# A change to a kernel

A Trainium2 kernel in raw Bass. Each change is traced through the code before it is run; then its result is given, and at the end why.

## The inputs

From the reference program:

~~~python
kernel_name = 'mk_recurrent_d1_jaxref_r8_0c49fc'
~~~

The reference program's inputs, by name, type and shape:

~~~text
L0_attn_x: float32 [2, 512, 512]
L0_attn_wq_a: float32 [192, 512]
L0_attn_q_norm_w: float32 [192]
L0_attn_wq_b: float32 [6144, 192]
L0_attn_wkv_a: float32 [128, 512]
L0_attn_kv_norm_w: float32 [64]
L0_attn_wkv_b: float32 [8192, 64]
L0_attn_wo: float32 [512, 4096]
L0_ffn_W_base: float32 [512, 512]
L0_ffn_b_base: float32 [512]
L0_ffn_W_router: float32 [8, 512]
L0_ffn_lora_A: float32 [8, 16, 512]
L0_ffn_lora_B: float32 [8, 512, 16]
~~~

## The kernel

This version passes the check below. Parts that the changes do not touch are left out, as marked.

~~~python
import concourse.bass as bass
from concourse import mybir
from contextlib import ExitStack
f32 = mybir.dt.float32
f32r = mybir.dt.float32r
f16 = mybir.dt.float16
bf16 = mybir.dt.bfloat16
u32 = mybir.dt.uint32
ALU = mybir.AluOpType
ACT = mybir.ActivationFunctionType
AX = mybir.AxisListType
P = 128
B, S, D = 2, 512, 512
NT = B * S // P
KD = D // P
NH, NOPE, ROPE, VD = 32, 128, 64, 128
QL, KL = 192, 64
NE, R = 8, 16
EPS_LN, EPS_RMS = 1e-5, 1e-6
LORA_SCALE = 32.0 / 16.0
NQ = S // P
HP = 2
NP = NH // HP
GP = 2
NI = NP // GP
UPI = GP * B * HP
NU = NI * UPI
SPI = UPI * NQ
NN = NU * NQ
OPI = GP * B
NO = NI * OPI
C1 = QL + KL + ROPE + NE * R + NE
cQ, cC, cK, cH, cL = 0, QL, QL + KL, QL + KL + ROPE, QL + KL + ROPE + NE * R
PS = 1024.0
MASKED = -1e37
CONSTS = 13
SWAP = [i ^ 1 for i in range(32)]
wQ = 0
wR = wQ + HP * 256
wK = wR + 2 * HP * ROPE
WAF = wK + HP * KL
wV = 0
wO = wV + HP * KL
WMF = wO + HP * D
def fillers(it, s):
    pair, uu, qt = it * GP + s // 16, (s % 16) // 4, s % 4
    out = []
    if qt == 0 and UPI * it + s // 4 + 2 < NU:
        out.append(("q", UPI * it + s // 4 + 2))
    if uu == 0 and qt == 1 and pair + 1 < NP:
        out.append(("A", pair + 1))
    if s % 8 == 3 and OPI * it + s // 8 >= 1:
        out.append(("OT", OPI * it + s // 8 - 1))
    if s in (2, 3) and it == 0:
        out.append(("HT", s - 2))
    if s in OUT_STEPS:
        out.append(("out", NT * (it - 1) + OUT_STEPS.index(s)) if it else ("ffn", OUT_STEPS.index(s)))
    if s in M_STEPS:
        out.append(("M", GP * it + M_STEPS.index(s)))
    return out
OUT_STEPS = [5, 6, 9, 10, 13, 14, 15, 18]
M_STEPS = [22, 26]
START = [("A", 0), ("q", 0), ("q", 1)]
DRAIN = [("OT", NO - 1)] + [("out", NT * (NI - 1) + t) for t in range(NT)]
RING = {}
for _item in START + [i for it in range(NI) for s in range(SPI) for i in fillers(it, s)] + DRAIN:
    RING[_item] = len(RING)
RPI = sum(len(fillers(1, s)) for s in range(SPI))
def W(it, value, rate):
    return value if isinstance(it, int) else it * rate + (value - rate)
def attention_kernel(nc, x, w1, wb, lbt, wp, qw, kvw, bb, cosq, sinq, cosk, sink, identd, maskd, identbd,
                     iotad, out):
    ctx = ExitStack()
    with ctx:
        def sb(name, shape, dt=f32):
            return ctx.enter_context(nc.sbuf_tensor(name, shape, dt))
        def sem(name):
            return ctx.enter_context(nc.semaphore(name))
        bank = [ctx.enter_context(nc.psum_tensor(f"bank{i}", [P, 512], f32)) for i in range(8)]
# ... lines 80 to 83 left out
        CQ = sb("CQ", [P, S])
        SQ = sb("SQ", [P, S])
        CK = sb("CK", [P, NQ, ROPE])
        SK = sb("SK", [P, NQ, ROPE])
# ... lines 88 to 99 left out
        WA = [Wbuf[:, i * WAF:(i + 1) * WAF] for i in range(2)]
        WM = [Wbuf[:, 2 * WAF + i * WMF:2 * WAF + (i + 1) * WMF] for i in range(2)]
        with ExitStack() as early:
            wbh, wbl = (early.enter_context(nc.sbuf_tensor(n, [P, KD, D], f32r)) for n in ("wbh", "wbl"))
# ... lines 104 to 109 left out
        QWl = [sb(f"QWl{i}", [P, 2, HP, P], f32r) for i in range(2)]
        q32 = [sb(f"q32_{i}", [P, S]) for i in range(2)]
        qs = [sb(f"qs{i}", [P, S]) for i in range(2)]
        nmax = sb("nmax", [P, 8])
        sums = sb("sums", [P, 4, NQ * HP])
        rinv = sb("rinv", [P, 2, NQ * HP])
        s_x = [sem(f"x{t}") for t in range(NT)]
        s_const, s_w1d, s_wbd = sem("constants_loaded"), sem("w1_loaded"), sem("wb_loaded")
        s_wa = [sem(f"query_weights{i}_loaded") for i in range(2)]
        s_wm = [sem(f"merge_weights{i}_loaded") for i in range(2)]
        s_wh, s_wl = sem("weights_high"), sem("weights_low")
        s_dv, s_sq = sem("vector_chain"), sem("sqrt_done")
        s_rms = sem("rms_done")
        s_varq = sem("variance_ready")
        s_xn, s_xt, s_xh, s_xl = sem("xn_ready"), sem("xT_psum"), sem("xT_high"), sem("xT_low")
        s_pr, s_prc = sem("proj_psum"), sem("proj_copied")
        s_id, s_cf, s_qn, s_qd, s_kc, s_ch = (sem("identity_loaded"), sem("latents_normed"), sem("qn_ready"),
                                              sem("qn_doubled"), sem("kc_ready"), sem("latents_high"))
        s_ms = sem("mean_squares_ready")
        s_qk, s_qkh, s_qkl = sem("kcqn_psum"), sem("kcqn_high"), sem("kcqn_low")
        s_pool = sem("gpsimd_chain")
        s_ed, s_ex = sem("router_gap_ready"), sem("router_exp")
        s_hw, s_wt = sem("lora_hidden_ready"), sem("expert_weights_ready")
        s_sig, s_g = sem("sigmoid_ready"), sem("gate_ready")
        s_full, s_drained = sem("filler_psum"), sem("filler_drained")
        s_hi = sem("filler_high")
        s_wrh, s_wr = sem("rope_weights_high"), sem("rope_weights_split")
        s_qv, s_qa, s_qh, s_ql = sem("q_sin"), sem("q_roped"), sem("q_high"), sem("q_low")
        s_S, s_max, s_exp = sem("scores"), sem("row_max"), sem("row_exp")
        s_T, s_ph, s_pl = sem("probsT"), sem("probsT_high"), sem("probsT_low")
        s_PV, s_ri, s_o = sem("latent_out"), sem("row_sums_inverted"), sem("latent_out_normed")
        s_acc, s_acc0 = sem("acc_added"), sem("acc_zeroed")
        s_fin, s_fm, s_fx, s_xr, s_out = (sem("attn_out_final"), sem("gated"), sem("residual_added"),
                                          sem("x_reloaded"), sem("stored"))
        def unit_of(n):
            return n // NQ
        start_ctx = ExitStack()
        def st(name, shape, dt=f32):
            return start_ctx.enter_context(nc.sbuf_tensor(name, shape, dt))
# ... lines 149 to 175 left out
        osb = [sb(f"osb{i}", [P, NQ, P]) for i in range(2)]
        OTh, OTl = sb("OTh", [P, GP, B * S], f32r), sb("OTl", [P, GP, B * S], f32r)
        Mh, Ml = sb("Mh", [P, GP, D], f32r), sb("Ml", [P, GP, D], f32r)
        block = ctx.enter_context(nc.Block())
        x_t = x.rearrange("b (q p) d -> p (b q) d", p=P)
# ... lines 181 to 183 left out
        def _(sp):
            for t in range(NT):
                if t >= 4:
                    sp.wait_ge(s_xn, t - 3)
                sp.dma_start(xin[t % 4][:, :], x_t[:, t, :]).then_inc(s_x[t], 16)
                if t == 1:
                    sp.dma_start(w1raw, w1).then_inc(s_w1d, 16)
                if t == 3:
                    sp.dma_start(wbraw, wb).then_inc(s_wbd, 16)
            def load(it, p, pair, which):
                if which == 0:
                    sp.dma_start(WA[p % 2], wp[pair, :, 0:WAF]).then_inc(s_wa[p % 2], 16)
                else:
                    sp.dma_start(WM[p % 2], wp[pair, :, WAF:WAF + WMF]).then_inc(s_wm[p % 2], 16)
            sp.wait_ge(s_wl, 1)
            load(0, 0, 0, 0)
            load(0, 1, 1, 0)
            sp.wait_ge(s_wl, 2)
            load(0, 0, 0, 1)
            load(0, 1, 1, 1)
            sp.wait_ge(s_drained, RING["A", 0] + 1)
            sp.wait_ge(s_wr, 1)
            load(0, 2, 2, 0)
            def loads(it, k):
                for j in range(GP):
                    p = GP * k + j + 1
                    if p + 2 < NP:
                        nxt = p + 2 if isinstance(it, int) else sp.snap(it * GP + (j + 3))
                        sp.wait_ge(s_drained, W(it, RING["A", p] + 1, RPI))
                        sp.wait_ge(s_wr, W(it, p + 1, GP))
                        load(it, p, nxt, 0)
                for j in range(GP):
                    p = GP * k + j
                    if p + 2 < NP:
                        nxt = p + 2 if isinstance(it, int) else sp.snap(it * GP + (j + 2))
                        sp.wait_ge(s_drained, W(it, RING["M", p] + 1, RPI))
                        load(it, p, nxt, 1)
            loads(0, 0)
            with sp.Fori(1, NI - 2) as i:
                loads(i, 1)
            loads(NI - 2, NI - 2)
            loads(NI - 1, NI - 1)
            sp.wait_ge(s_drained, RING["M", NP - 1] + 1)
            sp.dma_start(Wbuf[:, :].rearrange("p (t d) -> p t d", t=NT), x_t).then_inc(s_xr, 16)
            for t in range(NT):
                sp.wait_ge(s_fx, t + 1)
                sp.dma_start(out_t[:, t, :], acc[:, t, :]).then_inc(s_out, 16)
            sp.wait_ge(s_out, 16 * NT)
        @block.tensor
        def _(pe):
            pe.wait_ge(s_id, 16)
            three = ((0, 0), (0, 1), (1, 0))
            def x_transposes(t):
                pe.wait_ge(s_xn, t + 1)
                if t >= 2:
                    pe.wait_ge(s_xl, t - 1)
                for k in range(KD):
                    mm = pe.transpose(bank[t % 2][:, k * P:(k + 1) * P], xn[t % 2][:, k * P:(k + 1) * P], ident[:, :])
                mm.then_inc(s_xt, 1)
# ... lines 243 to 255 left out
            def key_query_transposes(t):
                if t % NQ == 0:
                    b = t // NQ
                    pe.wait_ge(s_kc, b + 1)
                    pe.wait_ge(s_qn, b + 1)
                    pe.wait_ge(s_qd, b + 1)
                if t >= 2:
                    pe.wait_ge(s_qkl, t - 1)
                for j, src in enumerate((kc[:, t, :], qn[:, t, 0:P], qn[:, t, P:2 * P])):
                    mm = pe.transpose(bank[4 + t % 2][:, j * P:(j + 1) * P], src, ident[:, :])
                mm.then_inc(s_qk, 1)
            x_transposes(0)
            for t in range(NT):
                if t + 1 < NT:
                    x_transposes(t + 1)
                project(t)
            def ring_slot(it, item):
                r = RING[item]
                if r >= 2:
                    pe.wait_ge(s_drained, W(it, r - 1, RPI))
                return rBank[r % 2]
            def absorb(it, p):
                dst = ring_slot(it, ("A", p))
                pe.wait_ge(s_wa[p % 2], W(it, 16 * (p // 2 + 1), 16 * GP // 2))
                w = WA[p % 2]
                for c in range(2):
                    for h in range(HP):
                        o = (c * HP + h) * KL
                        mm = pe.matmul(dst[:, o:o + KL], w[:, wQ + h * 256 + c * P:wQ + h * 256 + (c + 1) * P],
                                       w[:, wK + h * KL:wK + (h + 1) * KL], start=True, stop=True)
                mm.then_inc(s_full, 1)
            def query(it, u):
                p, b, h = u // 4, (u // 2) % 2, u % 2
                dst = ring_slot(it, ("q", u))
                if u % 4 == 0:
                    pe.wait_ge(s_drained, W(it, RING["A", p] + 1, RPI))
                    pe.wait_ge(s_wr, W(it, p + 1, GP))
                h_, l_ = QWh[p % 2], QWl[p % 2]
                cols = slice(b * S, (b + 1) * S)
                work = ((h_, 0, R1), (h_, 0, R2), (l_, 0, R1), (h_, 1, R3), (l_, 1, R3))
                for n, (w, c, r) in enumerate(work):
                    mm = pe.matmul(dst[:, :], w[:, c, h, :], r[:, cols], start=(n == 0), stop=(n == 4))
                mm.then_inc(s_full, 1)
            def merge(it, p):
                dst = ring_slot(it, ("M", p))
                pe.wait_ge(s_wm[p % 2], W(it, 16 * (p // 2 + 1), 16 * GP // 2))
                w = WM[p % 2]
                for h in range(HP):
                    mm = pe.matmul(dst[h * KL:(h + 1) * KL, :], w[:, wV + h * KL:wV + (h + 1) * KL],
                                   w[:, wO + h * D:wO + (h + 1) * D], start=True, stop=True)
                mm.then_inc(s_full, 1)
            def out_transposes(it, ob):
                dst = ring_slot(it, ("OT", ob))
                pe.wait_ge(s_o, W(it, ob + 1, OPI))
                for q in range(NQ):
                    mm = pe.transpose(dst[:, q * P:(q + 1) * P], osb[ob % 2][:, q, :], ident[:, :])
                mm.then_inc(s_full, 1)
            def out_project(it, ot):
                g, t = ot // NT, ot % NT
                dst = ring_slot(it, ("out", ot))
                if t == 0:
                    pe.wait_ge(s_drained, W(it, RING["OT", OPI * (g + 1) - 1] + 1, RPI))
                n = 0
                for j in range(GP):
                    for a, b in three:
                        mm = pe.matmul(dst[:, :], (OTh, OTl)[a][:, j, t * P:(t + 1) * P], (Mh, Ml)[b][:, j, :],
                                       start=(n == 0), stop=(n == 3 * GP - 1))
                        n += 1
                mm.then_inc(s_full, 1)
            def lora_transposes(it, g):
                dst = ring_slot(it, ("HT", g))
                pe.wait_ge(s_hw, 1)
                for j in range(4):
                    mm = pe.transpose(dst[:, j * P:(j + 1) * P], hw[:, 4 * g + j, :], ident[:, :])
                mm.then_inc(s_full, 1)
            def linear(it, t):
                dst = ring_slot(it, ("ffn", t))
                if t == 0:
                    pe.wait_ge(s_wl, 2)
                    pe.wait_ge(s_drained, RING["HT", 1] + 1)
                n, tok = 0, slice(t * P, (t + 1) * P)
                for k in range(KD):
                    for a, b in three:
                        pe.matmul(dst[:, :], (xTh, xTl)[a][:, k, tok], (wbh, wbl)[b][:, k, :],
                                  start=(n == 0), stop=False)
                        n += 1
                pe.matmul(dst[:, :], hwT[:, t, :], lbT[:, :], start=False, stop=True).then_inc(s_full, 1)
            fill = {"HT": lora_transposes, "ffn": linear, "A": absorb, "q": query, "M": merge, "OT": out_transposes, "out": out_project}
            def scores(it, n):
                u, qt = unit_of(n), n % NQ
                b = (u // 2) % 2
                if qt == 0:
                    pe.wait_ge(s_ql, W(it, u + 1, UPI))
                w = (qt + 1) * P
                dst = sBank[n % 2]
                for m, (a, k) in enumerate(((qh, kTh), (qh, kTl), (ql, kTh))):
                    pe.matmul(dst[:, 0:w], a[u % 4][:, qt * P:(qt + 1) * P], k[:, b * S:b * S + w],
                              start=(m == 0), stop=False)
                pe.matmul(dst[:, w - P:w], identb[:, :], mask[:, :], start=False, stop=True).then_inc(s_S, 1)
            def transposes(it, n):
                pe.wait_ge(s_exp, W(it, n + 1, SPI))
                if n >= 2:
                    pe.wait_ge(s_pl, W(it, n - 1, SPI))
                for k in range(n % NQ + 1):
                    mm = pe.transpose(tBank[n % 2][:, k * P:(k + 1) * P], Pr[n % 4][:, k * P:(k + 1) * P], ident[:, :])
                mm.then_inc(s_T, 1)
            def times_latents(it, n):
                u, qt = unit_of(n), n % NQ
                b, h, ob = (u // 2) % 2, u % 2, u // 2
                pe.wait_ge(s_pl, W(it, n + 1, SPI))
                if h == 0 and qt == 0 and ob >= 2:
                    pe.wait_ge(s_o, W(it, ob - 1, OPI))
                dst = oBank[ob % 2][:, (qt * HP + h) * KL:(qt * HP + h + 1) * KL]
                m, last = 0, 3 * (qt + 1) - 1
# ... lines 370 to 375 left out
            for t in range(NQ):
                key_query_transposes(t)
            for kind, i in START:
                fill[kind](0, i)
            for t in range(NQ, NT):
                key_query_transposes(t)
            def step(it, k, s):
                n = SPI * k + s
                transposes(it, n)
                if n + 2 < NN:
                    scores(it, n + 2)
                for kind, i in fillers(k, s):
                    fill[kind](it, i)
                if n >= 2:
                    times_latents(it, n - 2)
# ... lines 391 to 407 left out
        def _(act):
            pairs = ((ident, identd), (identb, identbd), (mask, maskd), (CQ, cosq), (SQ, sinq), (CK, cosk),
                     (SK, sink), (iota, iotad), (lbT, lbt))
            for dst, src in pairs:
                act.dma_start(dst[:], src).then_inc(s_id if dst is ident else s_const, 16)
            act.dma_start(qwb[:, :], qw.partition_broadcast(P)).then_inc(s_const, 16)
            act.dma_start(kvwb[:, :], kvw.partition_broadcast(P)).then_inc(s_const, 16)
# ... lines 415 to 417 left out
            def high_x(t):
                act.wait_ge(s_xt, t + 1)
                act.activation(xTh[:, :, t * P:(t + 1) * P], bank[t % 2][:, :].rearrange("p (k t) -> p k t", k=KD),
                               ACT.Copy).then_inc(s_xh, 1)
            def copy_projection(t):
                act.wait_ge(s_pr, t + 1)
                act.activation(pr[:, t, :], bank[2 + t % 2][:, 0:C1], ACT.Copy).then_inc(s_prc, 1)
            def root(t):
                act.wait_ge(s_varq, t + 1)
                act.activation(rstd[:, t:t + 1], mv[:, t, 1:2], ACT.Sqrt).then_inc(s_sq, 1)
            root(0)
            act.wait_ge(s_w1d, 16)
            act.activation(w1h[:, :, :], w1raw, ACT.Copy).then_inc(s_wh, 1)
            root(1)
            high_x(0)
            act.wait_ge(s_wbd, 16)
            act.activation(wbh[:, :, :], wbraw, ACT.Copy).then_inc(s_wh, 1)
            def copies(b):
                ts = slice(b * NQ, (b + 1) * NQ)
                act.wait_ge(s_cf, b + 1)
                act.activation(ch[:, ts, :], cf[:, ts, :], ACT.Copy).then_inc(s_ch, 1)
                act.wait_ge(s_qn, b + 1)
                act.activation(qn[:, ts, QL:256], qn[:, ts, P:QL], ACT.Copy).then_inc(s_qd, 1)
            for t in range(NT):
                if t + 2 < NT:
# ... lines 443 to 453 left out
            def high_kq(t):
                act.wait_ge(s_qk, t + 1)
                src = bank[4 + t % 2]
                for j, dst in enumerate((kTh, R1, R3)):
                    c = act.activation(dst[:, t * P:(t + 1) * P], src[:, j * P:(j + 1) * P], ACT.Copy)
                c.then_inc(s_qkh, 1)
            def high(it, item):
                kind, i = item
                r = RING[item]
                src = rBank[r % 2]
                if kind == "A":
                    act.wait_ge(s_full, W(it, r + 1, RPI))
                    act.activation(QWh[i % 2][:, :, :, 0:KL], src[:, 0:4 * KL].rearrange("p (c h k) -> p c h k", c=2, h=2),
                                   ACT.Copy).then_inc(s_hi, 1)
                    act.activation(QWh[i % 2][:, :, :, KL:P],
                                   WA[i % 2][:, wR:wR + 4 * ROPE].rearrange("p (c h k) -> p c h k", c=2, h=2),
                                   ACT.Copy).then_inc(s_wrh, 1)
                if kind == "M":
                    act.wait_ge(s_full, W(it, r + 1, RPI))
                    act.activation(Mh[:, i % GP, :], src[:, :], ACT.Identity, scale=kvs[:, 0:1]).then_inc(s_hi, 1)
                if kind == "OT":
                    act.wait_ge(s_full, W(it, r + 1, RPI))
                    act.activation(OTh[:, (i // B) % GP, (i % B) * S:(i % B + 1) * S], src[:, :], ACT.Copy).then_inc(s_hi, 1)
            def high_query(it, u):
                act.wait_ge(s_qa, W(it, u + 1, UPI))
                if u >= 4:
                    act.wait_ge(s_S, W(it, NQ * (u - 3), SPI))
                act.activation(qh[u % 4][:, :], q32[u % 2][:, :], ACT.Copy).then_inc(s_qh, 1)
            def exps(it, n):
                u, qt = unit_of(n), n % NQ
                w = (qt + 1) * P
                act.wait_ge(s_max, W(it, n + 1, SPI))
                act.activation(Pr[n % 4][:, 0:w], sBank[n % 2][:, 0:w], ACT.Exp, bias=nmax[:, n % 8:n % 8 + 1],
                               scale=1.0, accum_out=sums[:, (u // 2) % 4, qt * HP + u % 2:qt * HP + u % 2 + 1])\
                   .then_inc(s_exp, 1)
            def high_probs(it, n):
                w = (n % NQ + 1) * P
                act.wait_ge(s_T, W(it, n + 1, SPI))
                if n >= 4:
                    act.wait_ge(s_PV, W(it, n - 3, SPI))
                act.activation(Ph[n % 4][:, 0:w], tBank[n % 2][:, 0:w], ACT.Copy, scale=PS).then_inc(s_ph, 1)
            for t in range(NQ):
                high_kq(t)
            high(0, ("A", 0))
            copies(1)
            high_query(0, 0)
            for t in range(NQ, NT):
                high_kq(t)
            high_query(0, 1)
            act.wait_ge(s_ed, 1)
            act.activation(eg[:, :], gap[:, :], ACT.Exp).then_inc(s_ex, 1)
            def step(it, k, s):
                n = SPI * k + s
                high_probs(it, n)
                if n + 2 < NN:
                    exps(it, n + 2)
                for item in fillers(k, s):
                    high(it, item)
                if s % 4 == 2 and UPI * k + s // 4 + 2 < NU:
                    high_query(it, UPI * k + s // 4 + 2)
            act.wait_ge(s_hw, 1)
            exps(0, 0)
            exps(0, 1)
            for s in range(SPI):
                step(0, 0, s)
            with act.Fori(1, NI - 1) as i:
                for s in range(SPI):
                    step(i, 1, s)
            for s in range(SPI):
                step(NI - 1, NI - 1, s)
            high(0, DRAIN[0])
            for t in range(NT):
                if t >= 4:
# ... lines 527 to 529 left out
        def _(pool):
            chain = [0]
            def link(ins):
                chain[0] += 1
                ins.then_inc(s_pool, 1)
                pool.wait_ge(s_pool, chain[0])
# ... lines 536 to 541 left out
            def rope_weights(it, p):
                pool.wait_ge(s_wrh, W(it, p + 1, GP))
                raw = WA[p % 2][:, wR:wR + 4 * ROPE].rearrange("p (c h k) -> p c h k", c=2, h=2)
                hi, lo = QWh[p % 2][:, :, :, KL:P], QWl[p % 2][:, :, :, KL:P]
                pool.tensor_tensor(lo, raw, hi.bitcast(f32), ALU.subtract).then_inc(s_wr, 1)
            def rope(it, u):
                i = u % 2
                if u >= 1:
                    pool.wait_ge(s_ql, W(it, u, UPI))
                if u % 4 == 3 and u // 4 + 1 < NP or u == 0:
                    pool.wait_ge(s_wr, W(it, (u + 1) // 4 + 1, GP))
                if u == 2:
                    pool.wait_ge(s_hw, 1)
                if u == UPI + 2:
                    pool.wait_ge(s_acc0, 1)
                pool.wait_ge(s_drained, W(it, RING["q", u] + 1, RPI))
                pool.tensor_tensor(qs[i][KL:P, :], qs[i][KL:P, :], SQ[KL:P, :], ALU.mult).then_inc(s_qv, 1)
                pool.wait_ge(s_qv, W(it, u + 1, UPI))
                pool.tensor_tensor(q32[i][KL:P, :], q32[i][KL:P, :], qs[i][KL:P, :], ALU.add).then_inc(s_qa, 1)
                pool.wait_ge(s_qh, W(it, u + 1, UPI))
                pool.tensor_tensor(ql[u % 4][:, :], q32[i][:, :], qh[u % 4][:, :].bitcast(f32), ALU.subtract)\
                    .then_inc(s_ql, 1)
            def keys(b):
                ts = slice(b * NQ, (b + 1) * NQ)
                pool.wait_ge(s_prc, (b + 1) * NQ)
# ... lines 567 to 569 left out
                te = t2[:, ts, :].rearrange("p t (j a) -> p t j a", a=2)
                pool.tensor_tensor(kc[:, ts, KL:], xk, CK[:, :, :], ALU.mult)
                pool.tensor_tensor(te[:, :, :, 0], xe[:, :, :, 1], se[:, :, :, 0], ALU.mult)
                link(pool.tensor_tensor(te[:, :, :, 1], xe[:, :, :, 0], se[:, :, :, 1], ALU.mult))
                pool.tensor_tensor(kc[:, ts, KL:], kc[:, ts, KL:], t2[:, ts, :], ALU.add)
                pool.wait_ge(s_cf, b + 1)
                pool.tensor_tensor(kc[:, ts, 0:KL], cf[:, ts, :], kvw_s[:, :].unsqueeze(1).to_broadcast([P, NQ, KL]),
                                   ALU.mult).then_inc(s_kc, 1)
                pool.wait_ge(s_ch, b + 1)
                link(pool.tensor_tensor(cl[:, ts, :], cf[:, ts, :], ch[:, ts, :], ALU.subtract))
            pool.wait_ge(s_const, 16 * CONSTS)
            link(pool.tensor_scalar(kvw_s[:, :], kvwb[:, :], float(NOPE + ROPE) ** -0.5, 1.0, ALU.mult, ALU.mult))
            keys(0)
            keys(1)
# ... lines 584 to 587 left out
            pool.tensor_tensor(hw[:, :, :].rearrange("p t (e r) -> p (t e) r", e=NE),
                               pr[:, :, cH:cH + NE * R].rearrange("p t (e r) -> p t e r", e=NE),
                               oh[:, 0, :, :].unsqueeze(3).to_broadcast([P, NT, NE, R]), ALU.mult).then_inc(s_hw, 1)
            def step(it, k, s):
                for kind, i in fillers(k, s):
                    if kind == "A":
                        rope_weights(it, i)
                    if kind == "q":
                        rope(it, i)
            for s in range(SPI):
                step(0, 0, s)
            pool.wait_ge(s_full, RING["ffn", NT - 1] + 1)
            pool.memset(acc[:, :, :], 0.0).then_inc(s_acc0, 1)
            with pool.Fori(1, NI - 1) as i:
# ... lines 602 to 605 left out
            for t in range(NT):
                pool.wait_ge(s_sig, t + 1)
                pool.tensor_tensor(gate[:, t, :], gate[:, t, :], Pr[t % 4][:, :], ALU.mult).then_inc(s_g, 1)
            for t in range(NT):
                if t == 0:
# ... lines 611 to 614 left out
        def _(dve):
            chain = [0]
            def link(ins):
                chain[0] += 1
                ins.then_inc(s_dv, 1)
                dve.wait_ge(s_dv, chain[0])
            def variance(t):
                dve.wait_ge(s_x[t], 16)
                link(dve.bn_stats(stats[:, t, :], xin[t % 4][:, :]))
                link(dve.bn_aggr(mv[:, t, :], stats[:, t, :]))
                dve.tensor_scalar(mv[:, t, 1:2], mv[:, t, 1:2], EPS_LN, None, ALU.add).then_inc(s_varq, 1)
            def normalise(t):
                dve.wait_ge(s_sq, t + 1)
                link(dve.reciprocal(rstd[:, t:t + 1], rstd[:, t:t + 1]))
                if t >= 2:
                    dve.wait_ge(s_xt, t - 1)
                dve.tensor_scalar(xn[t % 2][:, :], xin[t % 4][:, :], mv[:, t, 0:1], rstd[:, t:t + 1],
                                  ALU.subtract, ALU.mult).then_inc(s_xn, 1)
            def low_x(t):
                dve.wait_ge(s_xh, t + 1)
                tok = slice(t * P, (t + 1) * P)
                dve.tensor_tensor(xTl[:, :, tok], bank[t % 2][:, :].rearrange("p (k t) -> p k t", k=KD),
                                  xTh[:, :, tok].bitcast(f32), ALU.subtract).then_inc(s_xl, 1)
            def squares(t):
                dve.wait_ge(s_prc, t + 1)
                dve.tensor_tensor_reduce(qn[:, t, 0:QL], pr[:, t, cQ:cQ + QL], pr[:, t, cQ:cQ + QL], 1.0 / QL, EPS_RMS,
                                         ALU.mult, ALU.add, ms[:, t, 0:1])
                ins = dve.tensor_tensor_reduce(cf[:, t, :], pr[:, t, cC:cC + KL], pr[:, t, cC:cC + KL], 1.0 / KL, EPS_RMS,
                                               ALU.mult, ALU.add, ms[:, t, 1:2])
                if t % NQ == NQ - 1:
                    ins.then_inc(s_ms, 1)
            def latents(b):
                ts = slice(b * NQ, (b + 1) * NQ)
                dve.wait_ge(s_rms, b + 1)
                link(dve.reciprocal(ms[:, ts, :], ms[:, ts, :]))
                for t in range(b * NQ, (b + 1) * NQ):
                    ins = dve.tensor_scalar(cf[:, t, :], pr[:, t, cC:cC + KL], ms[:, t, 1:2], None, ALU.mult)
                ins.then_inc(s_cf, 1)
                for t in range(b * NQ, (b + 1) * NQ):
                    ins = dve.scalar_tensor_tensor(out=qn[:, t, 0:QL], in0=pr[:, t, cQ:cQ + QL], scalar=ms[:, t, 0:1],
                                                   in1=qwb[:, :], op0=ALU.mult, op1=ALU.mult)
                ins.then_inc(s_qn, 1)
# ... lines 657 to 662 left out
            for t in range(NT):
# ... lines 664 to 670 left out
                if t == 0:
                    dve.wait_ge(s_const, 16 * CONSTS)
                    dve.tensor_scalar(kvs[:, :], kvcol[:, :], 1.0 / PS, None, ALU.mult)
                if t == NT - 3:
                    latents(0)
            def low_kq(t):
                dve.wait_ge(s_qkh, t + 1)
                src = bank[4 + t % 2]
                c = slice(t * P, (t + 1) * P)
                dve.tensor_tensor(kTl[:, c], src[:, 0:P], kTh[:, c].bitcast(f32), ALU.subtract)
                dve.tensor_tensor(R2[:, c], src[:, P:2 * P], R1[:, c].bitcast(f32), ALU.subtract)
                dve.tensor_tensor(R3[KL:P, c], src[KL:P, 2 * P:3 * P], R3[KL:P, c].bitcast(f32), ALU.subtract)\
                   .then_inc(s_qkl, 1)
            def drain(it, item):
                kind, i = item
                r = RING[item]
                src = rBank[r % 2]
                if kind == "A":
                    dve.wait_ge(s_hi, W(it, HI[item] + 1, HPI))
                    dst = QWh[i % 2][:, :, :, 0:KL]
                    dve.tensor_tensor(QWl[i % 2][:, :, :, 0:KL], src[:, 0:4 * KL].rearrange("p (c h k) -> p c h k", c=2, h=2),
                                      dst.bitcast(f32), ALU.subtract).then_inc(s_drained, 1)
                if kind == "M":
                    dve.wait_ge(s_hi, W(it, HI[item] + 1, HPI))
                    dve.scalar_tensor_tensor(out=Ml[:, i % GP, :], in0=src[:, :], scalar=kvs[:, 0:1],
                                             in1=Mh[:, i % GP, :].bitcast(f32), op0=ALU.mult, op1=ALU.subtract)\
                       .then_inc(s_drained, 1)
                if kind == "OT":
                    dve.wait_ge(s_hi, W(it, HI[item] + 1, HPI))
                    j, c = (i // B) % GP, slice((i % B) * S, (i % B + 1) * S)
                    dve.tensor_tensor(OTl[:, j, c], src[:, :], OTh[:, j, c].bitcast(f32), ALU.subtract)\
                       .then_inc(s_drained, 1)
                if kind == "q":
                    dve.wait_ge(s_full, W(it, r + 1, RPI))
                    if i >= 2:
                        dve.wait_ge(s_ql, W(it, i - 1, UPI))
                    dve.tensor_tensor(q32[i % 2][:, :], src[:, :], CQ[:, :], ALU.mult)
                    dve.stream_shuffle(qs[i % 2][KL:P, :], src[KL:P, :], SWAP).then_inc(s_drained, 1)
                if kind == "HT":
                    dve.wait_ge(s_full, r + 1)
                    dve.tensor_copy(hwT[:, 4 * i:4 * i + 4, :], src[:, :].rearrange("p (t c) -> p t c", t=4))\
                       .then_inc(s_drained, 1)
                if kind == "ffn":
                    dve.wait_ge(s_full, r + 1)
                    dve.tensor_tensor(gate[:, i, :], src[:, :], bbb[:, :], ALU.add).then_inc(s_drained, 1)
                if kind == "out":
                    t = i % NT
                    dve.wait_ge(s_full, W(it, r + 1, RPI))
                    if i == 0 or not isinstance(it, int):
                        dve.wait_ge(s_acc0, 1)
                    ins = dve.tensor_tensor(acc[:, t, :], acc[:, t, :], src[:, :], ALU.add)
                    ins.then_inc(s_drained, 1)
                    if i >= NT * (NI - 1):
                        dve.wait_ge(s_drained, r + 1)
                        dve.wait_ge(s_g, t + 1)
                        dve.tensor_tensor(acc[:, t, :], acc[:, t, :], gate[:, t, :], ALU.mult).then_inc(s_fm, 1)
            for t in range(NQ):
                low_kq(t)
            drain(0, START[0])
            latents(1)
            for item in START[1:]:
                drain(0, item)
            for t in range(NQ, NT):
                low_kq(t)
# ... lines 735 to 745 left out
            dve.wait_ge(s_ex, 1)
            link(dve.tensor_scalar(p12[:, 1, :], eg[:, :], 1.0, 1.0 / LORA_SCALE, ALU.add, ALU.mult))
            link(dve.reciprocal(p12[:, 0, :], p12[:, 1, :]))
            link(dve.tensor_tensor(p12[:, 1, :], eg[:, :], p12[:, 0, :], ALU.mult))
            for j in range(2):
                ins = dve.tensor_tensor(oh[:, j, :, :], oh[:, j, :, :],
                                        p12[:, j, :].unsqueeze(2).to_broadcast([P, NT, NE]), ALU.mult)
            link(ins)
            dve.tensor_tensor(oh[:, 0, :, :], oh[:, 0, :, :], oh[:, 1, :, :], ALU.add).then_inc(s_wt, 1)
            def row_max(it, n):
                w = (n % NQ + 1) * P
                dve.wait_ge(s_S, W(it, n + 1, SPI))
                dve.tensor_reduce(nmax[:, n % 8:n % 8 + 1], sBank[n % 2][:, 0:w], AX.X, ALU.max, negate=True)\
                   .then_inc(s_max, 1)
            def low_probs(it, n):
                w = (n % NQ + 1) * P
                dve.wait_ge(s_ph, W(it, n + 1, SPI))
                dve.scalar_tensor_tensor(out=Pl[n % 4][:, 0:w], in0=tBank[n % 2][:, 0:w], scalar=PS,
                                         in1=Ph[n % 4][:, 0:w], op0=ALU.mult, op1=ALU.subtract).then_inc(s_pl, 1)
            def normalise_block(it, ob):
                dve.wait_ge(s_PV, W(it, NQ * HP * (ob + 1), SPI))
                dve.reciprocal(rinv[:, ob % 2, :], sums[:, ob % 4, :]).then_inc(s_ri, 1)
                dve.wait_ge(s_ri, W(it, ob + 1, OPI))
                dve.tensor_tensor(osb[ob % 2][:, :, :].rearrange("p q (h c) -> p (q h) c", h=HP),
                                  oBank[ob % 2][:, :].rearrange("p (m c) -> p m c", c=KL),
                                  rinv[:, ob % 2, :].unsqueeze(2).to_broadcast([P, NQ * HP, KL]), ALU.mult)\
                   .then_inc(s_o, 1)
            def step(it, k, s):
                n = SPI * k + s
                if n + 2 < NN:
                    row_max(it, n + 2)
                low_probs(it, n)
                if s % 8 == 2 and n > 8:
                    normalise_block(it, OPI * k + s // 8 - 1)
                for item in fillers(k, s):
                    drain(it, item)
            row_max(0, 0)
            row_max(0, 1)
            for s in range(SPI):
                step(0, 0, s)
            with dve.Fori(1, NI - 1) as i:
                for s in range(SPI):
                    step(i, 1, s)
            for s in range(SPI):
                step(NI - 1, NI - 1, s)
            normalise_block(0, NO - 1)
            for item in DRAIN:
                drain(0, item)
HI = {}
for _item in RING:
    if _item[0] in ("A", "M", "OT"):
        HI[_item] = len(HI)
HPI = 2 * GP + OPI
_OUTS = [((B, S, D), "float32")]
def _tables():
# ... lines 801 to 812 left out
    return cosq, sinq, cosk, sink, np.eye(P, dtype=np.float32), mask, np.tile(np.arange(NE, dtype=np.float32), (P, 1))
def kernel(**inputs):
# ... lines 815 to 819 left out
    def by_rows(w):
        return w.reshape(KD, P, -1).transpose(1, 0, 2)
# ... lines 822 to 840 left out
    for name, v in zip(names, arrays_in):
        v = np.ascontiguousarray(v)
        arrays[f"in_{name}"] = v
        args.append(nc.dram_tensor(f"in_{name}", v.shape, mybir.dt.from_np(v.dtype), kind="ExternalInput").ap())
    args.append(nc.dram_tensor("out_0", _OUTS[0][0], f32, kind="ExternalOutput").ap())
# ... lines 846 to 849 left out
~~~

## The check

Each version is built for the chip and then run in the instruction-level simulator with its race detector on. The run must end, and the outputs must be finite and agree with the reference within bounds. A version can fail by a data race, a semaphore race, a deadlock, NaN or inf, wrong values, a read of memory that it has not written, or a refusal by the build. The simulator fills memory that was never written with NaN and refuses most reads of bytes that still belong to an earlier tile.

## Change 1, to the kernel above

~~~diff
--- before.py
+++ after.py
@@ -34,7 +34,6 @@
 PS = 1024.0
 MASKED = -1e37
 CONSTS = 13
-SWAP = [i ^ 1 for i in range(32)]
 wQ = 0
 wR = wQ + HP * 256
 wK = wR + 2 * HP * ROPE
@@ -49,7 +48,7 @@
         out.append(("q", UPI * it + s // 4 + 2))
     if uu == 0 and qt == 1 and pair + 1 < NP:
         out.append(("A", pair + 1))
-    if s % 8 == 3 and OPI * it + s // 8 >= 1:
+    if s % 8 == 5 and OPI * it + s // 8 >= 1:
         out.append(("OT", OPI * it + s // 8 - 1))
     if s in (2, 3) and it == 0:
         out.append(("HT", s - 2))
@@ -58,14 +57,18 @@
     if s in M_STEPS:
         out.append(("M", GP * it + M_STEPS.index(s)))
     return out
-OUT_STEPS = [5, 6, 9, 10, 13, 14, 15, 18]
+OUT_STEPS = [6, 7, 10, 11, 14, 15, 18, 19]
 M_STEPS = [22, 26]
+LAG_A, LAG_D = 1, 1
 START = [("A", 0), ("q", 0), ("q", 1)]
 DRAIN = [("OT", NO - 1)] + [("out", NT * (NI - 1) + t) for t in range(NT)]
 RING = {}
 for _item in START + [i for it in range(NI) for s in range(SPI) for i in fillers(it, s)] + DRAIN:
     RING[_item] = len(RING)
+ORDER = list(RING)
+DR = {_item: _n + 1 for _n, _item in enumerate(i for i in ORDER if i[0] != "q")}
 RPI = sum(len(fillers(1, s)) for s in range(SPI))
+DPI = RPI - UPI
 def W(it, value, rate):
     return value if isinstance(it, int) else it * rate + (value - rate)
 def attention_kernel(nc, x, w1, wb, lbt, wp, qw, kvw, bb, cosq, sinq, cosk, sink, identd, maskd, identbd,
@@ -134,7 +137,8 @@
         s_full, s_drained = sem("filler_psum"), sem("filler_drained")
         s_hi = sem("filler_high")
         s_wrh, s_wr = sem("rope_weights_high"), sem("rope_weights_split")
-        s_qv, s_qa, s_qh, s_ql = sem("q_sin"), sem("q_roped"), sem("q_high"), sem("q_low")
+        s_sw = [sem(f"q_swapped{i}") for i in range(2)]
+        s_qc, s_qv, s_qa, s_qh, s_ql = sem("q_copied"), sem("q_sin"), sem("q_roped"), sem("q_high"), sem("q_low")
         s_S, s_max, s_exp = sem("scores"), sem("row_max"), sem("row_exp")
         s_T, s_ph, s_pl = sem("probsT"), sem("probsT_high"), sem("probsT_low")
         s_PV, s_ri, s_o = sem("latent_out"), sem("row_sums_inverted"), sem("latent_out_normed")
@@ -201,29 +205,35 @@
             sp.wait_ge(s_wl, 2)
             load(0, 0, 0, 1)
             load(0, 1, 1, 1)
-            sp.wait_ge(s_drained, RING["A", 0] + 1)
+            sp.wait_ge(s_drained, DR["A", 0])
             sp.wait_ge(s_wr, 1)
             load(0, 2, 2, 0)
-            def loads(it, k):
-                for j in range(GP):
-                    p = GP * k + j + 1
-                    if p + 2 < NP:
-                        nxt = p + 2 if isinstance(it, int) else sp.snap(it * GP + (j + 3))
-                        sp.wait_ge(s_drained, W(it, RING["A", p] + 1, RPI))
-                        sp.wait_ge(s_wr, W(it, p + 1, GP))
-                        load(it, p, nxt, 0)
-                for j in range(GP):
-                    p = GP * k + j
-                    if p + 2 < NP:
-                        nxt = p + 2 if isinstance(it, int) else sp.snap(it * GP + (j + 2))
-                        sp.wait_ge(s_drained, W(it, RING["M", p] + 1, RPI))
-                        load(it, p, nxt, 1)
-            loads(0, 0)
+            def swap(it, u):
+                i = u % 2
+                sp.wait_ge(s_qc, W(it, u + 1, UPI))
+                sp.dma_start(qs[i][KL:P:2, :], q32[i][KL + 1:P:2, :]).then_inc(s_sw[i], 16)
+                sp.dma_start(qs[i][KL + 1:P:2, :], q32[i][KL:P:2, :]).then_inc(s_sw[i], 16)
+            def step(it, k, s):
+                for kind, p in fillers(k, s):
+                    if kind == "q":
+                        swap(it, p)
+                    if kind in ("A", "M") and p + 2 < NP:
+                        sp.wait_ge(s_drained, W(it, DR[kind, p], DPI))
+                        if kind == "A":
+                            sp.wait_ge(s_wr, W(it, p + 1, GP))
+                        nxt = p + 2 if isinstance(it, int) else sp.snap(it * GP + (p + 2 - GP * k))
+                        load(it, p, nxt, 0 if kind == "A" else 1)
+            swap(0, 0)
+            swap(0, 1)
+            for s in range(SPI):
+                step(0, 0, s)
             with sp.Fori(1, NI - 2) as i:
-                loads(i, 1)
-            loads(NI - 2, NI - 2)
-            loads(NI - 1, NI - 1)
-            sp.wait_ge(s_drained, RING["M", NP - 1] + 1)
+                for s in range(SPI):
+                    step(i, 1, s)
+            for k in (NI - 2, NI - 1):
+                for s in range(SPI):
+                    step(k, k, s)
+            sp.wait_ge(s_drained, DR["M", NP - 1])
             sp.dma_start(Wbuf[:, :].rearrange("p (t d) -> p t d", t=NT), x_t).then_inc(s_xr, 16)
             for t in range(NT):
                 sp.wait_ge(s_fx, t + 1)
@@ -272,7 +282,11 @@
             def ring_slot(it, item):
                 r = RING[item]
                 if r >= 2:
-                    pe.wait_ge(s_drained, W(it, r - 1, RPI))
+                    kind, i = ORDER[r - 2]
+                    if kind == "q":
+                        pe.wait_ge(s_qc, W(it, i + 1, UPI))
+                    else:
+                        pe.wait_ge(s_drained, W(it, DR[kind, i], DPI))
                 return rBank[r % 2]
             def absorb(it, p):
                 dst = ring_slot(it, ("A", p))
@@ -288,7 +302,7 @@
                 p, b, h = u // 4, (u // 2) % 2, u % 2
                 dst = ring_slot(it, ("q", u))
                 if u % 4 == 0:
-                    pe.wait_ge(s_drained, W(it, RING["A", p] + 1, RPI))
+                    pe.wait_ge(s_drained, W(it, DR["A", p], DPI))
                     pe.wait_ge(s_wr, W(it, p + 1, GP))
                 h_, l_ = QWh[p % 2], QWl[p % 2]
                 cols = slice(b * S, (b + 1) * S)
@@ -314,7 +328,7 @@
                 g, t = ot // NT, ot % NT
                 dst = ring_slot(it, ("out", ot))
                 if t == 0:
-                    pe.wait_ge(s_drained, W(it, RING["OT", OPI * (g + 1) - 1] + 1, RPI))
+                    pe.wait_ge(s_drained, W(it, DR["OT", OPI * (g + 1) - 1], DPI))
                 n = 0
                 for j in range(GP):
                     for a, b in three:
@@ -332,7 +346,7 @@
                 dst = ring_slot(it, ("ffn", t))
                 if t == 0:
                     pe.wait_ge(s_wl, 2)
-                    pe.wait_ge(s_drained, RING["HT", 1] + 1)
+                    pe.wait_ge(s_drained, DR["HT", 1])
                 n, tok = 0, slice(t * P, (t + 1) * P)
                 for k in range(KD):
                     for a, b in three:
@@ -468,6 +482,11 @@
                     act.activation(QWh[i % 2][:, :, :, KL:P],
                                    WA[i % 2][:, wR:wR + 4 * ROPE].rearrange("p (c h k) -> p c h k", c=2, h=2),
                                    ACT.Copy).then_inc(s_wrh, 1)
+                if kind == "q":
+                    act.wait_ge(s_full, W(it, r + 1, RPI))
+                    if i >= 2:
+                        act.wait_ge(s_ql, W(it, i - 1, UPI))
+                    act.activation(q32[i % 2][:, :], src[:, :], ACT.Copy).then_inc(s_qc, 1)
                 if kind == "M":
                     act.wait_ge(s_full, W(it, r + 1, RPI))
                     act.activation(Mh[:, i % GP, :], src[:, :], ACT.Identity, scale=kvs[:, 0:1]).then_inc(s_hi, 1)
@@ -496,20 +515,22 @@
                 high_kq(t)
             high(0, ("A", 0))
             copies(1)
+            high(0, ("q", 0))
             high_query(0, 0)
             for t in range(NQ, NT):
                 high_kq(t)
+            high(0, ("q", 1))
             high_query(0, 1)
             act.wait_ge(s_ed, 1)
             act.activation(eg[:, :], gap[:, :], ACT.Exp).then_inc(s_ex, 1)
             def step(it, k, s):
                 n = SPI * k + s
                 high_probs(it, n)
+                for item in fillers(k, s - LAG_A) if s >= LAG_A else ():
+                    high(it, item)
                 if n + 2 < NN:
                     exps(it, n + 2)
-                for item in fillers(k, s):
-                    high(it, item)
-                if s % 4 == 2 and UPI * k + s // 4 + 2 < NU:
+                if s % 4 == 3 and UPI * k + s // 4 + 2 < NU:
                     high_query(it, UPI * k + s // 4 + 2)
             act.wait_ge(s_hw, 1)
             exps(0, 0)
@@ -554,7 +575,8 @@
                     pool.wait_ge(s_hw, 1)
                 if u == UPI + 2:
                     pool.wait_ge(s_acc0, 1)
-                pool.wait_ge(s_drained, W(it, RING["q", u] + 1, RPI))
+                pool.wait_ge(s_sw[i], W(it, 32 * (u // 2 + 1), 32 * UPI // 2))
+                pool.tensor_tensor(q32[i][KL:P, :], q32[i][KL:P, :], CQ[KL:P, :], ALU.mult)
                 pool.tensor_tensor(qs[i][KL:P, :], qs[i][KL:P, :], SQ[KL:P, :], ALU.mult).then_inc(s_qv, 1)
                 pool.wait_ge(s_qv, W(it, u + 1, UPI))
                 pool.tensor_tensor(q32[i][KL:P, :], q32[i][KL:P, :], qs[i][KL:P, :], ALU.add).then_inc(s_qa, 1)
@@ -700,12 +722,6 @@
                     j, c = (i // B) % GP, slice((i % B) * S, (i % B + 1) * S)
                     dve.tensor_tensor(OTl[:, j, c], src[:, :], OTh[:, j, c].bitcast(f32), ALU.subtract)\
                        .then_inc(s_drained, 1)
-                if kind == "q":
-                    dve.wait_ge(s_full, W(it, r + 1, RPI))
-                    if i >= 2:
-                        dve.wait_ge(s_ql, W(it, i - 1, UPI))
-                    dve.tensor_tensor(q32[i % 2][:, :], src[:, :], CQ[:, :], ALU.mult)
-                    dve.stream_shuffle(qs[i % 2][KL:P, :], src[KL:P, :], SWAP).then_inc(s_drained, 1)
                 if kind == "HT":
                     dve.wait_ge(s_full, r + 1)
                     dve.tensor_copy(hwT[:, 4 * i:4 * i + 4, :], src[:, :].rearrange("p (t c) -> p t c", t=4))\
@@ -721,7 +737,7 @@
                     ins = dve.tensor_tensor(acc[:, t, :], acc[:, t, :], src[:, :], ALU.add)
                     ins.then_inc(s_drained, 1)
                     if i >= NT * (NI - 1):
-                        dve.wait_ge(s_drained, r + 1)
+                        dve.wait_ge(s_drained, DR[item])
                         dve.wait_ge(s_g, t + 1)
                         dve.tensor_tensor(acc[:, t, :], acc[:, t, :], gate[:, t, :], ALU.mult).then_inc(s_fm, 1)
             for t in range(NQ):
@@ -774,11 +790,11 @@
                 n = SPI * k + s
                 if n + 2 < NN:
                     row_max(it, n + 2)
+                for item in fillers(k, s - LAG_D) if s >= LAG_D else ():
+                    drain(it, item)
                 low_probs(it, n)
-                if s % 8 == 2 and n > 8:
+                if s % 8 == 3 and n > 8:
                     normalise_block(it, OPI * k + s // 8 - 1)
-                for item in fillers(k, s):
-                    drain(it, item)
             row_max(0, 0)
             row_max(0, 1)
             for s in range(SPI):
~~~

### Trace

1. Hunks in order.
- `SWAP` goes. OT fillers move from `s % 8 == 3` to `== 5`, `OUT_STEPS` shifts, and `LAG_A`, `LAG_D`, `ORDER`, `DR`, `DPI` arrive.
- New semaphores are `s_sw[0..1]` and `s_qc`.
- SP: `loads` becomes a per-step walk with two swap DMAs (q32 to qs) per q.
- PE: `ring_slot` waits on `s_qc` or `s_drained` by kind; three other `s_drained` values change.
- ACT copies q from rBank to q32, fillers lag by one and precede `exps`, and `high_query` moves to `s % 4 == 3`.
- Pool waits on `s_sw` and multiplies q32 rows 64..127 by CQ.
- DVE loses its q branch; its drains lag and precede `low_probs`; `normalise_block` moves to `s % 8 == 3`.

2. Counts. A full iteration has 8 q, 2 A, 4 OT, 8 out and 2 M, so RPI=24 and DPI=16. Iteration 0 has 3 OT, 2 HT and 8 ffn, so 25 items, 17 of them non-q. With `("A",0)`, `s_drained` ends iteration 0 at 18 and iteration 1 at 34. RPI is even, so the rBank parity in the rolled loop holds.

3. Does a lag lose an item? Steps read `fillers(k, s - 1)` for s=1..31, so only step 31's fillers would vanish. At s=31, qt=3, and 31 is in neither list, with 31%8=7. No item is lost. DVE order without q equals the order of `DR`.

4. `ring_slot` across the back edge. At k=1, s=0, q10 looks at `ORDER[r-2]` = q9, giving `W(it, 10, 8)`: 10 at it=1 and 18 at it=2, where q17 is the corresponding item. At s=1, A3 looks at OT2, DR 18: `it*16+2` is 18, then 34, matching step 2. At the start, q1 (r=2) waits for A0 with DR=1, q2 waits `s_qc` 1, and A1 waits `s_qc` 2. In the drain, OT31 waits for M15. A q bank is now read by ACT alone, so `s_qc` frees it completely.

5. Is the ACT write of q32 safe? `act.wait_ge(s_ql, W(it, i - 1, UPI))` waits for Pool's last subtract of unit i-2, which read q32 and followed the qs add. Since `s_ql` follows `s_qh`, ACT's own read in `high_query` is done too. The swap DMA waits for `s_qc` u+1 and so inherits the same release of qs.

6. Swap data. `qs[KL:P:2]` takes rows 65,67..127 and `qs[KL+1:P:2]` takes 64,66..126, 32 rows each: the old `i ^ 1`. The step lies in dim 0, where the Trainium skill's DMA engine page says the DGE takes the partition. The exactly-one-row rule is for compute operands, and neither slice is one. The two DMAs write disjoint rows.

7. Could `s_sw` be met early? Each unit adds 16+16, and the wait is `32*(u//2+1)`, reachable only when both DMAs are complete. That page warns about two in-flight DMAs sharing a semaphore when the wait is below their total. Here the next pair on `s_sw[i]` belongs to u+2, whose `s_qc` required `s_ql` >= u+1, after Pool passed its wait. Four units per parity per iteration give the rate 128.

8. Pool arithmetic. The CQ multiply overwrites q32 in place only after `s_sw`, so the DMAs read raw q. The add waits for `s_qv`, carried by the following qs multiply; both multiplies and the add use partitions 64..127. The GPSIMD page says core k handles its own 16 partitions and starts N+1 after its share of N, so no add reads another core's rows. The last subtract reads rows 0..63, written by ACT and ordered through `s_qc`, SP and `s_sw`. Pool already waited for all constants, CQ among them.

9. Values. The old product covered all 128 rows; rows 0..63 are now plain copies. This needs `CQ[0:64]` to be ones. `_tables` is left out. The printed `kvw_s` carries the factor `(NOPE+ROPE)**-0.5` for the latent keys, which leaves no evident scale for those query rows, but this stays unproved.

10. Startup cycle? ACT runs `high A0`, `copies(1)`, then q0. PE q0 needs A0 drained by DVE and `s_wr` 1. Pool's `keys(1)` needs `s_cf` and `s_ch` 2, and the latter comes from `copies(1)`, already before q0. SP then does swap 0 and `high_query(0,0)` follows. q1 comes after `high_kq` 4..7, which do not need its evacuation. Pool lines 584 to 587, START ropes presumably, are left out.

11. Steady-state cycle? PE issues transposes(n), scores(n+2), then fillers. Each step has at most one item, so r-2 lies at least two steps back and is evacuated in an ACT or DVE step no later than the current one. Tightest: OT3 at s=5, out0 at s=6. PE step 6 waits for DVE step 6; DVE needs `row_max(8)` (score already issued) and ACT's high OT; ACT needs the OT3 transposes from PE step 5, transposes(6), and PV of n=2, from PE step 4. It closes.

12. SP order. SP takes q2, then A1, which needs `s_wr` 2. Pool reaches `rope_weights(1)` after rope(2), needing `high_query(2)` in ACT step 3 and A1's high in step 2. The next swap is q3 at s=4, copied in ACT step 5. Query 4 comes at s=8, and its scores at PE step 14 follow `high_query` at step 11. Loads for i=1..5: A gives `2i+3`, `2i+4`, M gives `2i+2`, `2i+3`, at most 14. Iteration 6 loads A15.

13. Reuse of OTh, Mh, osb. In iteration k, outs for b=0 run at 6,7,10,11 and OT(4k) overwrites that half at 13; b=1 outs run at 14,15,18,19 and OT(4k+1) comes at 21. M comes at 22 and 26. Writers wait on `s_full` from in-order matmuls. `normalise_block` at step 8ob+11 finds PV finished at PE step 8ob+9, before OT at 8ob+13. `times_latents` of block ob at 8ob+2 needs block ob-2, normalised at 8ob-5. osb(ob-2) was read at 8ob-3 and drained at 8ob-2.

14. ACT reorder. `exps(n+2)` reuses Pr of n-2 after `high_probs(n)` saw `s_T`, unchanged. The final x reload waits for `DR["M",15]`; SP already waited for `s_qc` 64, after query 60 saw `s_wr` 16, so WA is idle.

15. Weighing. No fault stands in the printed lines. The riskiest new access is the pair of swap DMAs with the in-place q32 rewrite, closed by `pool.wait_ge(s_sw[i], W(it, 32 * (u // 2 + 1), 32 * UPI // 2))`. What remains open is `CQ[0:64]` and any unseen wait on `s_drained` with old counts. The forecast is a pass.

Verdict before the run: it passes the check (chance of passing: 82 in 100).

### Result

The version passed the check.

## Why change 1 passed

A near version failed with a data race:

~~~text
RaceCondition: Single-core race (core 0)
WRITE(q32_0) without proper synchronization with prior op READ(q32_0) that updates q_swapped0 to 16, but this WRITE only waited on q_swapped0 >= 0. The prior op is SDMA packets on HWDGE queue of SP (qSPDynamicHW) engines 0,1,2,3,4,5,6,7,8,9,10,11,12,13,14,15 (#15 on engine 0).
Prior Instruction I-76 :  SP DMACopy wait:S[q_copied]>=1 out=[dt.float32@qs0_set+32768:[[1024, 32], [1, 512]]] in=[dt.float32@q32_0_set+33280:[[1024, 32], [1, 512]]] queue=qSPDynamicHW mode=Copy oob_is_err=True cce_op=AluOpType.bypass single_packet=False ant_dge_precooked=False  update:S[q_swapped0]+=16
[cut]
~~~

From that version to this one:

~~~diff
--- before.py
+++ after.py
@@ -576,7 +576,6 @@
                 if u == UPI + 2:
                     pool.wait_ge(s_acc0, 1)
-                pool.wait_ge(s_qc, W(it, u + 1, UPI))
+                pool.wait_ge(s_sw[i], W(it, 32 * (u // 2 + 1), 32 * UPI // 2))
                 pool.tensor_tensor(q32[i][KL:P, :], q32[i][KL:P, :], CQ[KL:P, :], ALU.mult)
-                pool.wait_ge(s_sw[i], W(it, 32 * (u // 2 + 1), 32 * UPI // 2))
                 pool.tensor_tensor(qs[i][KL:P, :], qs[i][KL:P, :], SQ[KL:P, :], ALU.mult).then_inc(s_qv, 1)
                 pool.wait_ge(s_qv, W(it, u + 1, UPI))
~~~

The easiest place to break is the new in-place rotation of `q32[i][KL:P, :]`. SP reads the raw rows with two DMAs into `qs[i]`, while Pool overwrites those rows with the `CQ` product. `pool.wait_ge(s_sw[i], W(it, 32 * (u // 2 + 1), 32 * UPI // 2))` now stands before that multiply. Each unit adds 16 + 16, and no later pair can start on that semaphore before `s_ql` for the unit, so 32 per unit means both reads and writes are done.

The near version waited there only on `s_qc`, which shows that ACT's copy landed but not that the DMAs had read it; its `s_sw` wait came after the multiply. Its message fits: I-76 reads `q32_0` from offset 33280, row 65 of 512 floats, and writes `qs0` from 32768, row 64. That is the first swap DMA. The write "only waited on q_swapped0 >= 0". The cut message does not name the writer; it is likely the `CQ` multiply.

The deciding rule comes from the message and the DMA skill page: a transfer is finished only at its full completion count. The near version was not run on a chip; there a swap DMA could copy rows already multiplied by `CQ`, which would give wrong sine terms in the query rows.

The trace in hindsight. Steps 7 and 8 decided it: the `s_sw` total covers both DMAs, and the multiply follows it. Recounting gives the same numbers: 25 items with 17 non-q in iteration 0, RPI 24, DPI 16, `s_drained` 18 then 34, `s_sw` rate 128, and loads up to pair 14 in the rolled loop. Step 8 left one handover unnamed: the add starts at partition 64 and the subtract at 0, so different Q7 cores serve rows 64..127; `pool.wait_ge(s_qh, ...)`, reached through `s_qa` and ACT, orders them. Step 9 rested on left-out `_tables`; the passing check supports rows 0..63 of `CQ` acting as ones. Step 10 guessed at left-out Pool lines, and step 15 left unseen `s_drained` waits open; the pass settles both for the simulator.

To carry over. When a DMA is put between a producer and an in-place rewrite of the same buffer, check that the rewrite itself comes after something that proves every DMA reading it complete, as the wait for the full completion count does here; a wait on the producer does not cover those reads.
